# A change to a kernel

A Trainium2 kernel in raw Bass. Each change is traced through the code before it is run; then its result is given, and at the end why.

## The inputs

From the reference program:

~~~python
kernel_name = 'mk_sandwich_d1_jaxref_r4_96e569'
~~~

The reference program's inputs, by name, type and shape:

~~~text
L0_attn_hidden_states: float32 [16, 512, 512]
L0_attn_Wq: float32 [512, 512]
L0_attn_bq: float32 [512]
L0_attn_Wk: float32 [512, 512]
L0_attn_bk: float32 [512]
L0_attn_Wv: float32 [512, 512]
L0_attn_bv: float32 [512]
L0_attn_Wo: float32 [512, 512]
L0_attn_bo: float32 [512]
L0_ffn_gate_w: float32 [1408, 512]
L0_ffn_up_w: float32 [1408, 512]
L0_ffn_down_w: float32 [512, 1408]
L0_ffn_gate_s: float32 [1408]
L0_ffn_up_s: float32 [1408]
L0_ffn_down_s: float32 [512]
~~~

## The kernel

This version passes the check below. Parts that the changes do not touch are left out, as marked.

~~~python
from contextlib import ExitStack
import numpy as np
import concourse.bass as bass
from concourse import mybir
F32 = mybir.dt.float32
F16 = mybir.dt.float16
I32 = mybir.dt.int32
ALU = mybir.AluOpType
ACT = mybir.ActivationFunctionType
AX = mybir.AxisListType
RMAX = bass.bass_isa.ReduceOp.max
P = 128
NB, T, C = 16, 512, 512
# ... lines 14 to 21 left out
NG = H // HG
SLOT = 64
SHIFT_UNIT = 32768.0
NU = 5
def held(engine, value):
    return value if isinstance(value, int) else engine.to_reg(value)
def wait_if_any(engine, semaphore, value):
    if not isinstance(value, int) or value > 0:
        engine.wait_ge(semaphore, value)
# ... lines 31 to 38 left out
def attention_phase(nc, x, wT, bias_row, bias_columns, rope_cos, rope_sin, slots, weighed, recips, x1):
    ctx = ExitStack()
    with ctx:
        def sb(name, shape, dt=F32):
            return ctx.enter_context(nc.sbuf_tensor(name, shape, dt))
        def pb(name, shape, dt=F32):
            return ctx.enter_context(nc.psum_tensor(name, shape, dt))
        def sem(name):
            return ctx.enter_context(nc.semaphore(name))
        w_hi = sb("w_hi", [P, 4, NC, C], F16)
        w_lo = sb("w_lo", [P, 4, NC, C], F16)
        bias_sb = sb("bias_sb", [P, C])
        bias_columns_sb = sb("bias_columns_sb", [P, 4, NC])
        bias_qk = sb("bias_qk", [P, 2, NC])
        bias_v = sb("bias_v", [P, NC])
        cos_sb = sb("cos_sb", [P, T])
        sin_sb = sb("sin_sb", [P, T])
        ident = sb("ident", [P, P])
        ident16 = sb("ident16", [P, P], F16)
        causal = sb("causal", [P, T])
        neg_half = sb("neg_half", [P, NT])
        largest = sb("largest", [P, 8])
        largest_all = sb("largest_all", [P, 4])
        power = sb("power", [P, 4])
        scale = sb("scale", [P, 4])
        unscale = sb("unscale", [P, 4])
        exp_scale = sb("exp_scale", [P, 1])
        out_unscale = sb("out_unscale", [P, 1])
        xn = sb("xn", [P, NT, C])
        xr = sb("xr", [P, NT, C])
        xT_hi = sb("xT_hi", [P, 2, NC, T], F16)
        xT_lo = sb("xT_lo", [P, 2, NC, T], F16)
        aT_hi = sb("aT_hi", [P, NC + 2, T], F16)
        aT_lo = sb("aT_lo", [P, NC + 2, T], F16)
        biased = sb("biased", [P, 2, T])
        turned = sb("turned", [P, T])
        roped = sb("roped", [P, 2, T])
        half = sb("half", [P, 2, 2, T], F16)
        qT = sb("qT", [P, NC, 4, T], F16)
        kT = sb("kT", [P, NC, 4, T], F16)
        vs = sb("vs", [P, NC, NT, 8, 32])
        probs = sb("probs", [P, 2, NU, 2, T])
        staged = probs[:, :, :, :, :].rearrange("p b u j t -> p (b u j t)")[:, 0:4 * NC * C].rearrange(
            "p (n c o) -> p n c o", n=4, c=NC)
# ... lines 83 to 89 stand in the diff
        sums = sb("sums", [P, 8 * T // P])
        y = sb("projected", [P, NT, C])
        stats = sb("stats", [P, NT, 6])
        mv = sb("mv", [P, NT, 2])
        var = sb("var", [P, NT])
        rstd = sb("rstd", [P, NT])
        minus_mean = sb("minus_mean", [P, NT])
        offset = sb("offset", [P, NT])
        stats1 = sb("stats1", [P, NT, 6])
        mv1 = sb("mv1", [P, NT, 2])
        var1 = sb("var1", [P, NT])
        rstd1 = sb("rstd1", [P, NT])
        minus_mean1 = sb("minus_mean1", [P, NT])
        offset1 = sb("offset1", [P, NT])
        mx = pb("mx", [P, 4, T])
        ts = pb("ts", [P, 2, T])
        xb = pb("xb", [P, 2, T])
        xb16 = xb[:, :, :].bitcast(F16)
        weights_in = [sem(f"weights_in{n}") for n in range(4)]
        padding = sem("padding")
        pads_out = sem("pads_out")
        weights_hi = sem("weights_hi")
        tables_in = sem("tables_in")
        consts = sem("consts")
        largest_ready = sem("largest_ready")
        largest_reduced = sem("largest_reduced")
        setup_step = sem("setup_step")
        setup_done = sem("setup_done")
        x_in = sem("x_in")
        xr_in = sem("xr_in")
        x1_out = sem("x1_out")
        ln1_step = sem("ln1_step")
        var_ready = sem("var_ready")
        rstd_ready = sem("rstd_ready")
        offset_ready = sem("offset_ready")
        xn_ready = sem("xn_ready")
        xT_full = sem("xT_full")
        xT_hi_done = sem("xT_hi_done")
# ... lines 128 to 141 left out
        mx_full = sem("mx_full")
        mx_read = sem("mx_read")
        shift_step = sem("shift_step")
        shift_ready = sem("shift_ready")
        shift_full = sem("shift_full")
        shift_read = sem("shift_read")
        shift_in = sem("shift_in")
        ts_full = sem("ts_full")
        ts_read = sem("ts_read")
        masked = sem("masked")
        av_full = sem("av_full")
        oT_ready = sem("oT_ready")
        weighed_out = sem("weighed_out")
        sums_in = sem("sums_in")
        recip_done = sem("recip_done")
        recips_out = sem("recips_out")
        averaged_in = sem("averaged_in")
        averaged_done = sem("averaged_done")
        aT_hi_done = sem("aT_hi_done")
        aT_ready = sem("aT_ready")
        out_full = sem("out_full")
        out_read = sem("out_read")
        out_step = sem("out_step")
        var1_ready = sem("var1_ready")
        rstd1_ready = sem("rstd1_ready")
        offset1_ready = sem("offset1_ready")
        projected_normed = sem("projected_normed")
        x1_ready = sem("x1_ready")
        SCALES_AT = 2 + SCALE_STEPS
        ROWS_OF = (slice(DH, DH + SLOT), slice(0, SLOT))
        SHIFT_ROWS = slice(SLOT - 2, SLOT + 2)
        NS = NG * NU
        AHEAD = 2 * NU
        QUERIES_OF_UNIT = (((0, 3, 0),), ((1, 3, 0),), ((0, 2, 0), (0, 0, 3 * P)), ((1, 2, 0), (1, 0, 3 * P)),
                           ((0, 1, 0), (1, 1, 2 * P)))
        KEYS_OF_UNIT = (((0, 0, 0),), ((1, 0, 0),), ((0, 1, 0), (0, 3, 3 * P)), ((1, 1, 0), (1, 3, 3 * P)),
                        ((0, 2, 0), (1, 2, 2 * P)))
        PLACE_OF_KEYS = {(pair, kt): (u, at) for u in range(NU) for pair, kt, at in KEYS_OF_UNIT[u]}
# ... lines 180 to 186 stand in the diff
        WEIGHTS_BEFORE = {("qk", 0): 1, ("qk", 1): 2, ("v", 0): 4}
# ... lines 188 to 199 stand in the diff
                          (("av", (g - 1) % NG, (g - 1) // NG), 1 - r)]
            if TURNED[g]:
                BANK_USES.append((TURNED[g], r))
                r = 1 - r
            BANK_USES.append((V_OR_OUT[g], r))
            r = 1 - r
        USE_AT = {(kind, n): k for k, ((kind, n, _), _) in enumerate(BANK_USES)}
        def bank_of(kind, n):
            return BANK_USES[USE_AT[kind, n]][1]
        FREED_BY = {"qk": ((cosine_done, 8),), "v": ((v_read, NC),), "out": ((out_read, NT),),
                    "s": ((shift_read, NG),), "av": ((oT_ready, NG),), "x": ((xT_ready, NC),)}
        def exists(i):
            return not isinstance(i, int) or 0 <= i < NB
        def in_turn(kind, seq):
            return exists(seq) and not (kind == "x" and isinstance(seq, int) and seq == 0)
        def wait_for_bank(pe, i, kind, n):
            at = USE_AT[kind, n]
            bank = BANK_USES[at][1]
            for back in range(1, 2 * len(BANK_USES)):
                (was, m, owner), used = BANK_USES[(at - back) % len(BANK_USES)]
                seq = i + (at - back) // len(BANK_USES) + owner
                if used == bank and i + (at - back) // len(BANK_USES) >= -1 and in_turn(was, seq):
                    for semaphore, per in FREED_BY[was]:
                        pe.wait_ge(semaphore, per * seq + m + 1)
                    return
        block = ctx.enter_context(nc.Block())
        @block.sync
        def _(sp):
            sp.dma_start(xn[:, :, :], x[0, :, :, :]).then_inc(x_in, 16)
            for n in range(4):
                sp.dma_start(staged[:, n, :, :], wT[n]).then_inc(weights_in[n], 16)
            sp.dma_start(bias_sb[:, :], bias_row).then_inc(tables_in, 16)
            sp.dma_start(bias_columns_sb[:, :, :], bias_columns).then_inc(tables_in, 16)
            sp.dma_start(cos_sb[:, :], rope_cos).then_inc(tables_in, 16)
            sp.dma_start(sin_sb[:, :], rope_sin).then_inc(tables_in, 16)
            sp.dma_start(xr[:, :, :], x[0, :, :, :]).then_inc(xr_in, 16)
            sp.wait_ge(padding, 4)
            for n in range(2):
                for first in (0, SLOT):
                    sp.dma_start(slots[n, :, first:first + DH, :].rearrange("jp r t -> r jp t"),
                                 half[0:DH, n, 0:1, :].broadcast_to([DH, 8, T])).then_inc(pads_out, 16)
            def send_slots(i, n):
                ct, which = divmod(n, 2)
                b = n % 2
                halved, fetched = held(sp, 8 * i + n + 1), held(sp, 32 * (NC * i + ct))
                sp.wait_ge(qk_lo, halved)
                wait_if_any(sp, k_in if which else q_in, fetched)
                rows = slots[which, :, DH:SLOT, :].rearrange("jp (e d s) t -> e jp d (s t)", e=2, s=3)
                both_at, high_at = ((slice(0, 2 * T), slice(2 * T, 3 * T)), (slice(T, 3 * T), slice(0, T)))[which]
                for e in range(2):
                    part = slice(64 * e, 64 * e + 64)
                    sp.dma_start(rows[e][:, :, both_at], half[part, b, :, :]).then_inc(slots_out, 16)
                    sp.dma_start(rows[e][:, :, high_at], half[part, b, 0, :]).then_inc(slots_out, 16)
            def fetch_slots(i, n):
                ct, which = divmod(n, 2)
                dst, arrived = ((qT, q_in), (kT, k_in))[which]
                sp.wait_ge(slots_out, 64 * (8 * i + n + 1))
                if isinstance(i, int) and i == 0 and n < 2:
                    sp.wait_ge(pads_out, 64)
                for j in range(2):
# ... lines 260 to 271 stand in the diff
                wait_if_any(sp, averaged_in, fetched)
                sp.dma_start(weighed[g // 2, g % 2, :, :], oT[:, :]).then_inc(weighed_out, 16)
            def fetch_sums(i, c):
                written = held(sp, 16 * (NC * i + c))
                sp.wait_ge(weighed_out, 16 * (NG * i + 2 * c + 2))
                wait_if_any(sp, recips_out, written)
                heads = weighed[c, :, :, :].rearrange("g (h r) t -> (g h) r t", r=32)
                sp.dma_start(sums[:, :], heads[:, DH, :].rearrange("h (a k) -> h a k", k=8 * T // P)).then_inc(sums_in, 16)
            def send_recips(i, c):
                divided, fetched = held(sp, NC * i + c + 1), held(sp, 32 * (NC * (i - 1) + c + 1))
                sp.wait_ge(recip_done, divided)
                wait_if_any(sp, averaged_in, fetched)
                sp.dma_start(recips[c], sums[:, :]).then_inc(recips_out, 16)
            def fetch_weighed(i, c):
                consumed = held(sp, NC * i + c)
                sp.wait_ge(recips_out, 16 * (NC * i + c + 1))
                wait_if_any(sp, aT_ready, consumed)
                heads = weighed[c, :, :, :].rearrange("g (h r) t -> (g h) r t", r=32)
                of_head = recips[c].rearrange("(h o a) k -> h o (a k)", h=8, o=1)
                sp.dma_start(spread[:, :], of_head.broadcast_to([8, DH, T])).then_inc(averaged_in, 16)
                sp.dma_start(averaged[:, :], heads[:, 0:DH, :]).then_inc(averaged_in, 16)
            def body(i):
                for s in range(NS):
                    g, u = divmod(s, NU)
                    n, owner = QUERIES_KEYS[g - 1]
                    owner += (g - 1) // NG
                    if u == 4 and exists(i + (g - 1) // NG):
# ... lines 299 to 314 stand in the diff
                        c, of = FETCHED[g]
                        if exists(i + of):
                            fetch_weighed(i + of, c)
# ... lines 318 to 327 stand in the diff
            body(0)
            body(1)
            with sp.Fori(2, NB - 2) as i:
                body(i)
            body(NB - 2)
            body(NB - 1)
            body(NB)
            body(NB + 1)
            sp.wait_ge(x1_out, 16 * NB)
        @block.gpsimd
        def _(pool):
            nc.gpsimd.memset(ident[:, :], 0.0).then_inc(consts, 1)
            nc.gpsimd.memset(ident16[:, :], 0.0).then_inc(consts, 1)
            nc.gpsimd.memset(causal[:, :], 0.0).then_inc(consts, 1)
            nc.gpsimd.memset(neg_half[:, :], -0.5).then_inc(consts, 1)
            pool.wait_ge(consts, 4)
            for m in (ident, ident16):
                nc.gpsimd.affine_select(out=m[:, :], in_=m[:, :], compare_op=ALU.not_equal, fill=1.0, base=0,
                                        pattern=[[-1, P]], channel_multiplier=1).then_inc(consts, 1)
            tri = causal[:, T - P:T]
            nc.gpsimd.affine_select(out=tri, in_=tri, compare_op=ALU.is_ge, fill=-1e38, base=0,
                                    pattern=[[-1, P]], channel_multiplier=1).then_inc(consts, 1)
            nc.gpsimd.memset(half[:, 0, 0, :], 0.0).then_inc(padding, 1)
            nc.gpsimd.memset(half[:, 1, 0, :], SHIFT_UNIT).then_inc(padding, 1)
            for ct in range(NC):
                nc.gpsimd.memset(vs[:, ct, :, :, DH + 1:32], 0.0)
                last = nc.gpsimd.memset(vs[:, ct, :, :, DH:DH + 1], 1.0)
            last.then_inc(padding, 2)
            def inverse_root(i, ready, v, out, done, minus_mean, offset, offset_done):
                pool.wait_ge(ready, i + 1)
                nc.gpsimd.tensor_tensor(out, v, neg_half[:, :], ALU.pow).then_inc(done, 1)
                pool.wait_ge(done, i + 1)
                nc.gpsimd.tensor_tensor(offset, minus_mean, out, ALU.mult).then_inc(offset_done, 1)
                return offset_done, i + 1
            def turn(i, n, before):
                b = n % 2
                pool.wait_ge(*before)
                pool.wait_ge(biased_ready, 8 * i + n + 1)
                nc.gpsimd.tensor_tensor(turned[0:64, :], biased[64:P, b, :], sin_sb[64:P, :], ALU.mult).then_inc(turn_step, 1)
                pool.wait_ge(turn_step, 8 * i + n + 1)
                nc.gpsimd.tensor_tensor(turned[64:P, :], biased[0:64, b, :], sin_sb[0:64, :], ALU.mult).then_inc(turned_done, 1)
                pool.wait_ge(turned_done, 8 * i + n + 1)
            def add_turned(i, n):
                b = n % 2
                pool.wait_ge(cosine_done, 8 * i + n + 1)
                nc.gpsimd.tensor_tensor(roped[:, b, :], roped[:, b, :], turned[:, :], ALU.add).then_inc(roped_done, 1)
                return roped_done, 8 * i + n + 1
            def mask(i, g, m):
                b = g % 2
                exps_done = held(pool, NS * i + NU * g + (2, 4, 4, 5)[m])
                pool.wait_ge(consts, 7)
                pool.wait_ge(ts_read, exps_done)
                first, end, step, at = ((0, 2, T, 0), (2, 4, T, 0), (2, 4, T, 3 * P), (4, 5, 2 * P, 0))[m]
                d = probs[:, b, first:end, :, :].rearrange("p u j t -> p (u j t)").rearrange(
                    "p (n t) -> p n t", t=step)[:, :, at:at + P]
                nc.gpsimd.affine_select(out=d, in_=d, compare_op=ALU.is_ge, fill=0.0, base=0,
                                        pattern=[[0, HG], [1, P]], channel_multiplier=-1).then_inc(masked, 1)
                return masked, NT * (NG * i + g) + m + 1
# ... lines 386 to 397 stand in the diff
                pool.wait_ge(averaged_in, 32 * (NC * i + c + 1))
                nc.gpsimd.tensor_tensor(averaged[:, :], averaged[:, :], spread[:, :], ALU.mult).then_inc(averaged_done, 1)
                return averaged_done, NC * i + c + 1
            def residual(i, t):
                if t == 0:
                    pool.wait_ge(xr_in, 16 * (i + 1))
                pool.wait_ge(projected_normed, NT * i + t + 1)
                nc.gpsimd.tensor_tensor(xr[:, t, :], xr[:, t, :], y[:, t, :], ALU.add).then_inc(x1_ready, 1)
                return x1_ready, NT * i + t + 1
            def body(i, before=None):
                for s in range(NS):
                    g, u = divmod(s, NU)
                    n, owner = QUERIES_KEYS[g]
                    ahead, due = divmod(s + AHEAD - NU, NS)
                    if u == 0 and exists(i + ahead):
                        before = shift_of_maxima(i + ahead, due // NU)
                    if u == 0 and exists(i + (g - 1) // NG):
                        before = mask(i + (g - 1) // NG, (g - 1) % NG, 3)
                    if u == 2 and exists(i + owner):
                        turn(i + owner, n, before)
                        before = add_turned(i + owner, n)
                    if u == 1 and g in AVERAGED:
                        c, of = AVERAGED[g]
                        if exists(i + of):
                            before = average(i + of, c)
                    if u == 4 and exists(i):
                        for m in range(3):
                            before = mask(i, g, m)
                    if s == ROOT_AT and exists(i + 2):
                        before = inverse_root(i + 2, var_ready, var[:, :], rstd[:, :], rstd_ready,
                                              minus_mean[:, :], offset[:, :], offset_ready)
                    if s == ROOT1_AT and exists(i - 2):
                        before = inverse_root(i - 2, var1_ready, var1[:, :], rstd1[:, :], rstd1_ready,
                                              minus_mean1[:, :], offset1[:, :], offset1_ready)
                    if exists(i - 2):
                        for t in RESIDUAL_AT.get(s, ()):
                            before = residual(i - 2, t)
            inverse_root(0, var_ready, var[:, :], rstd[:, :], rstd_ready,
# ... lines 436 to 448 left out
        def _(act):
            def high_of_x(i, c, bank):
                act.wait_ge(xT_full, NC * i + c + 1)
                nc.scalar.activation(xT_hi[:, i % 2, c, :], xb[:, bank, :], ACT.Copy).then_inc(xT_hi_done, 1)
            def high_of_attention(i, c):
                act.wait_ge(averaged_done, NC * i + c + 1)
                if c >= 2:
                    wait_if_any(act, out_full, NT * i)
                nc.scalar.activation(aT_hi[:, (NC * i + c) % (NC + 2), :], averaged[:, :], ACT.Identity,
                                     bias=bias_v[:, c:c + 1]).then_inc(aT_hi_done, 1)
            def read_v(i, ct):
                act.wait_ge(v_full, NC * i + ct + 1)
                nc.scalar.activation(vs[:, ct, :, :, 0:DH],
                                     xb[:, bank_of("v", ct), :].rearrange("p (t h d) -> p t h d", t=NT, h=8),
                                     ACT.Copy).then_inc(v_read, 1)
            def normalise_x(i, t):
                if t == 0:
                    act.wait_ge(offset_ready, i + 1)
                nc.scalar.activation(xn[:, t, :], xn[:, t, :], ACT.Identity, bias=offset[:, t:t + 1],
                                     scale=rstd[:, t:t + 1]).then_inc(xn_ready, 1)
            def normalise_projected(i, t):
                if t == 0:
                    act.wait_ge(offset1_ready, i + 1)
                nc.scalar.activation(y[:, t, :], y[:, t, :], ACT.Identity, bias=offset1[:, t:t + 1],
                                     scale=rstd1[:, t:t + 1]).then_inc(projected_normed, 1)
            def add_bias(i, n):
                ct, which = divmod(n, 2)
                act.wait_ge(qk_full, 8 * i + n + 1)
                nc.scalar.activation(biased[:, n % 2, :], xb[:, bank_of("qk", n), :], ACT.Identity,
                                     bias=bias_qk[:, which, ct:ct + 1]).then_inc(biased_ready, 1)
            def high_of_roped(i, n):
                if isinstance(i, int) and i == 0 and n < 2:
                    act.wait_ge(pads_out, 64)
                wait_if_any(act, slots_out, 64 * (8 * i + n - 1))
                act.wait_ge(roped_done, 8 * i + n + 1)
                nc.scalar.activation(half[:, n % 2, 0, :], roped[:, n % 2, :], ACT.Copy).then_inc(qk_hi, 1)
            def exponential(i, g, u):
                if u == 0:
                    wait_if_any(act, av_full, NG * i + g - 1)
                act.wait_ge(ts_full, NS * i + NU * g + u + 1)
# ... lines 489 to 497 stand in the diff
                nc.scalar.activation(oT[:, :], xb[:, bank_of("av", g), :], ACT.Copy).then_inc(oT_ready, 1)
            def body(i):
                for s in range(NS):
                    g, u = divmod(s, NU)
                    n, owner = QUERIES_KEYS[g]
                    if u == 2:
                        if exists(i + (g + 1) // NG):
                            read_shift(i + (g + 1) // NG, (g + 1) % NG)
                        if exists(i + owner):
                            add_bias(i + owner, n)
                    if u == 0:
                        kind, ct, of = V_OR_OUT[g - 1]
                        of += (g - 1) // NG
                        if kind == "v" and exists(i + of):
                            read_v(i + of, ct)
                    if u == 3:
                        if exists(i + (g - 1) // NG):
                            read_weighed(i + (g - 1) // NG, (g - 1) % NG)
                        if TURNED[g]:
                            kind, c, of = TURNED[g]
                            if in_turn(kind, i + of):
                                high_of_x(i + of, c, bank_of(kind, c))
                    if exists(i):
                        exponential(i, g, u)
                    if u == 4 and exists(i + owner):
                        high_of_roped(i + owner, n)
                    if u == 3 and g in AVERAGED:
                        c, of = AVERAGED[g]
                        if exists(i + of):
                            high_of_attention(i + of, c)
                    if exists(i + 2):
                        for t in NORMALISE_AT.get(s, ()):
                            normalise_x(i + 2, t)
                    if exists(i - 2):
                        for t in NORMALISE1_AT.get(s, ()):
                            normalise_projected(i - 2, t)
            for t in range(NT):
                normalise_x(0, t)
# ... lines 536 to 538 left out
            for n in range(4):
                nc.scalar.activation(w_hi[:, n, :, :], staged[:, n, :, :], ACT.Copy,
# ... lines 541 to 551 left out
        def _(dve):
# ... lines 553 to 582 left out
            def await_step(step_semaphore, value, stats_next=False):
                done = held(dve, value)
# ... lines 585 to 587 left out
            def statistics_of_x(i, t):
                arrived = held(dve, 16 * (i + 1))
# ... lines 590 to 592 left out
            def variance_of_x(i):
                await_step(ln1_step, (NT + 1) * i + NT, True)
                for t in range(NT):
                    last = nc.vector.bn_aggr(mv[:, t, :], stats[:, t, :])
                last.then_inc(ln1_step, 1)
                await_step(ln1_step, (NT + 1) * (i + 1))
                nc.vector.tensor_scalar(minus_mean[:, :], mv[:, :, 0], -1.0, None, ALU.mult)
                nc.vector.tensor_scalar(var[:, :], mv[:, :, 1], EPS, None, ALU.add).then_inc(var_ready, 1)
            def low_of_x(i, c, bank):
                dve.wait_ge(xT_hi_done, NC * i + c + 1)
                nc.vector.tensor_tensor(xT_lo[:, i % 2, c, :], xb[:, bank, :], xT_hi[:, i % 2, c, :],
                                        ALU.subtract).then_inc(xT_ready, 1)
            def reciprocal_of_sums(i, c):
                dve.wait_ge(sums_in, 16 * (NC * i + c + 1))
                nc.vector.reciprocal(sums[:, :], sums[:, :]).then_inc(recip_done, 1)
            def low_of_attention(i, c):
                dve.wait_ge(aT_hi_done, NC * i + c + 1)
                place = (NC * i + c) % (NC + 2)
                nc.vector.scalar_tensor_tensor(aT_lo[:, place, :], averaged[:, :], bias_v[:, c:c + 1], aT_hi[:, place, :],
                                               ALU.add, ALU.subtract).then_inc(aT_ready, 1)
            def cosine(i, n):
                ct, which = divmod(n, 2)
                wait_if_any(dve, qk_lo, 8 * i + n - 1)
                dve.wait_ge(biased_ready, 8 * i + n + 1)
                nc.vector.scalar_tensor_tensor(roped[:, n % 2, :], xb[:, bank_of("qk", n), :], bias_qk[:, which, ct:ct + 1],
                                               cos_sb[:, :], ALU.add, ALU.mult).then_inc(cosine_done, 1)
            def low_of_roped(i, n):
                dve.wait_ge(qk_hi, 8 * i + n + 1)
                nc.vector.tensor_tensor(half[:, n % 2, 1, :], roped[:, n % 2, :], half[:, n % 2, 0, :],
                                        ALU.subtract).then_inc(qk_lo, 1)
            def maxima(i, n):
                g, u = divmod(n, NU)
                filled, shifted = held(dve, NS * i + n + 1), held(dve, NG * i + g - 1)
                dve.wait_ge(consts, 7)
                if u == 0:
                    wait_if_any(dve, shift_ready, shifted)
                dve.wait_ge(mx_full, filled)
                for pair, qt, at in QUERIES_OF_UNIT[u]:
                    for j in range(2):
# ... lines 632 to 638 stand in the diff
                if t == 0:
                    wait_if_any(dve, x1_ready, NT * i)
                nc.vector.scalar_tensor_tensor(y[:, t, :], xb[:, bank_of("out", t), :], out_unscale[:, 0:1],
                                               bias_sb[:, :], ALU.mult, ALU.add).then_inc(out_read, 1)
            def statistics_of_projected(i, t):
                await_step(out_read, NT * i + t + 1, True)
                nc.vector.bn_stats(stats1[:, t, :], y[:, t, :]).then_inc(out_step, 1)
            def variance_of_projected(i):
                await_step(out_step, (NT + 1) * i + NT, True)
                for t in range(NT):
                    last = nc.vector.bn_aggr(mv1[:, t, :], stats1[:, t, :])
                last.then_inc(out_step, 1)
                await_step(out_step, (NT + 1) * (i + 1))
                nc.vector.tensor_scalar(minus_mean1[:, :], mv1[:, :, 0], -1.0, None, ALU.mult)
                nc.vector.tensor_scalar(var1[:, :], mv1[:, :, 1], EPS, None, ALU.add).then_inc(var1_ready, 1)
            def body(i):
                for s in range(NS):
                    g, u = divmod(s, NU)
                    if u == 0:
                        kind, n, owner = V_OR_OUT[g - 1]
                        owner += (g - 1) // NG
                        if kind == "out" and exists(i + owner):
                            bias_of_projected(i + owner, n)
                    if u == 4 and g in AVERAGED:
                        c, of = AVERAGED[g]
                        if exists(i + of):
                            low_of_attention(i + of, c)
                    if u == 4 and TURNED[g]:
                        kind, c, owner = TURNED[g]
                        if in_turn(kind, i + owner):
                            low_of_x(i + owner, c, bank_of(kind, c))
                    ahead, n = divmod(s + AHEAD, NS)
                    if u == 2 and exists(i + QUERIES_KEYS[g][1]):
                        cosine(i + QUERIES_KEYS[g][1], QUERIES_KEYS[g][0])
                    if exists(i + ahead):
                        maxima(i + ahead, n)
                    if u == 4 and g in SUMS_AT:
                        c, of = SUMS_AT[g]
# ... lines 677 to 703 left out
            low_of_x(0, 1, 1)
            largest_weight(2)
            largest_weight(3)
            scale_weights()
            low_of_x(0, 2, 0)
            low_of_x(0, 3, 1)
            low_of_weight(0)
            low_of_weight(1)
            body(-1)
            dve.wait_ge(setup_done, 4)
            body(0)
            for i in range(1, NB - 2):
                body(i)
            body(NB - 2)
            body(NB - 1)
            body(NB)
            body(NB + 1)
        @block.tensor
        def _(pe):
            def three_products(out, a_hi, a_lo, b_hi, b_lo, first, last):
                nc.tensor.matmul(out, a_hi, b_hi, start=first, stop=False)
                nc.tensor.matmul(out, a_hi, b_lo, start=False, stop=False)
                return nc.tensor.matmul(out, a_lo, b_hi, start=False, stop=last)
            def maxima(i, n):
                g, u = divmod(n, NU)
                ct = g // 2
                if u == 0 and g % 2 == 0:
                    pe.wait_ge(q_in, 32 * (NC * i + ct + 1))
                    pe.wait_ge(k_in, 32 * (NC * i + ct + 1))
                wait_if_any(pe, mx_read, NS * i + n - 1)
                for pair, qt, at in QUERIES_OF_UNIT[u]:
                    for j in range(2):
                        rows, p = slice(SLOT * j, SLOT * (j + 1)), 2 * (g % 2) + pair
                        last = nc.tensor.matmul(mx[:, 2 * (n % 2) + j, at:at + P * (qt + 1)],
                                                qT[rows, ct, p, P * qt:P * (qt + 1)],
                                                kT[rows, ct, p, 0:P * (qt + 1)], start=True, stop=True)
                last.then_inc(mx_full, 1)
            def transposed_scores(i, n):
# ... lines 742 to 748 stand in the diff
                        rows, p = slice(SLOT * j, SLOT * (j + 1)), 2 * (g % 2) + pair
                        last = nc.tensor.matmul(ts[:, j, at:at + T - P * kt], kT[rows, ct, p, P * kt:P * (kt + 1)],
                                                qT[rows, ct, p, P * kt:T], start=True, stop=True)
                last.then_inc(ts_full, 1)
            def weigh(i, g):
                bank = xb[:, bank_of("av", g), :]
                pe.wait_ge(masked, NT * (NG * i + g + 1))
                if g % 2 == 0:
                    pe.wait_ge(v_read, NC * i + g // 2 + 1)
                wait_for_bank(pe, i + (g + 1) // NG, "av", g)
                for kt in range(NT):
                    for h in range(HG):
                        pair, j = divmod(h, 2)
                        u, at = PLACE_OF_KEYS[pair, kt]
                        last = nc.tensor.matmul(bank[32 * h:32 * h + 32, P * kt:T], vs[:, g // 2, kt, HG * (g % 2) + h, :],
                                                probs[:, g % 2, u, j, at:at + T - P * kt], start=kt == 0,
                                                stop=kt == NT - 1, tile_position=(0, 32 * h), skip_group_check=True)
                last.then_inc(av_full, 1)
            def turn_shift(i, g):
                bank = bank_of("s", g)
                wait_for_bank(pe, i - (g == 0), "s", g)
                pe.wait_ge(shift_ready, NG * i + g + 1)
                for t in range(NT):
                    last = nc.tensor.transpose(xb16[0:8, bank, P * t:P * (t + 1)],
                                               shift[:, t, :, :, :].rearrange("p j a l -> p (j a l)"), ident16[:, :])
                last.then_inc(shift_full, 1)
            def turn_x(i, c, bank):
                if c == 0:
                    pe.wait_ge(xn_ready, NT * (i + 1))
                for t in range(NT):
                    last = nc.tensor.transpose(xb[:, bank, P * t:P * (t + 1)], xn[:, t, P * c:P * (c + 1)], ident[:, :])
                last.then_inc(xT_full, 1)
            def project_queries_keys(i, n, owner, part):
                ct, which = divmod(n, 2)
                seq, cols, out = i + owner, slice(P * ct, P * (ct + 1)), xb[:, bank_of("qk", n), :]
                if part == 0:
                    wait_for_bank(pe, i, "qk", n)
                    if seq == 0 and ("qk", n) in WEIGHTS_BEFORE:
# ... lines 787 to 794 left out
            def project_v(i, ct, owner, part):
                seq, cols, out = i + owner, slice(P * ct, P * (ct + 1)), xb[:, bank_of("v", ct), :]
# ... lines 797 to 800 left out
                for t in (2 * part, 2 * part + 1):
                    rows = slice(P * t, P * (t + 1))
# ... lines 803 to 807 left out
            def project_out(i, t, owner, part):
                seq, cols, out = i + owner, slice(P * t, P * (t + 1)), xb[:, bank_of("out", t), :]
# ... lines 810 to 819 left out
            def body(i):
                for s in range(NS):
# ... lines 822 to 832 left out
                    if u == 2:
                        if exists(i + (g - 1) // NG):
                            weigh(i + (g - 1) // NG, (g - 1) % NG)
                        if TURNED[g]:
                            kind, c, owner = TURNED[g]
                            if in_turn(kind, i + owner):
                                wait_for_bank(pe, i, kind, c)
                                turn_x(i + owner, c, bank_of(kind, c))
# ... lines 841 to 858 left out
def ffn_phase(nc, x1, gateT, upT, downT, gate_s, up_s, down_s, out):
    ctx = ExitStack()
    with ctx:
        def sb(name, shape, dt=F32):
            return ctx.enter_context(nc.sbuf_tensor(name, shape, dt))
# ... lines 864 to 868 left out
        gate_hi = sb("gate_hi", [P, NC, INTER], F16)
        gate_lo = sb("gate_lo", [P, NC, INTER], F16)
        up_hi = sb("up_hi", [P, NC, INTER], F16)
        up_lo = sb("up_lo", [P, NC, INTER], F16)
        down_hi = sb("down_hi", [P, NI, C], F16)
        down_lo = sb("down_lo", [P, NI, C], F16)
# ... lines 875 to 891 left out
        xT_hi = sb("f_xT_hi", [P, NC, T], F16)
        xT_lo = sb("f_xT_lo", [P, NC, T], F16)
        silu = sb("silu", [P, 2, T])
        hidden = sb("hidden", [P, 2, T])
        hid_hi = sb("hid_hi", [P, 3, T], F16)
        hid_lo = sb("hid_lo", [P, 3, T], F16)
# ... lines 898 to 988 left out
        def _(act):
            def high_of_x(i, channel_tiles):
                for c in channel_tiles:
                    act.wait_ge(xT_full, NC * i + c + 1)
                    nc.scalar.activation(xT_hi[:, c, :], gu[:, X_BANK[c], :], ACT.Copy).then_inc(hiT_done, 1)
            def sequence(i, last):
# ... lines 995 to 1000 left out
                for b in range(NI):
# ... lines 1002 to 1005 left out
                    nc.scalar.activation(hid_hi[:, b % 3, :], hidden[:, b % 2, :], ACT.Copy).then_inc(hid_hi_done, 1)
# ... lines 1007 to 1010 left out
            for n in (1, 2):
                nc.scalar.activation(high[n][:, :, :], raw[n][:, :, :], ACT.Copy,
                                     scale=scale[:, n:n + 1]).then_inc(weights_hi, 1)
            for n in range(3):
                act.wait_ge(weights_lo, n + 1)
                nc.scalar.activation(raw[n][:, :, :], low[n][:, :, :], ACT.Abs,
                                     accum_out=rest[:, n:n + 1]).then_inc(rest_ready, 1)
# ... lines 1018 to 1023 left out
        def _(dve):
# ... lines 1025 to 1060 left out
            def await_step(step_semaphore, value, stats_next=False):
                done = held(dve, value)
# ... lines 1063 to 1065 left out
            def variance_of_x(i):
# ... lines 1067 to 1075 left out
                nc.vector.tensor_scalar(var[:, :], mv[:, :, 1], EPS, None, ALU.add).then_inc(var_ready, 1)
# ... lines 1077 to 1082 left out
            def finish(i, part):
# ... lines 1084 to 1093 left out
                elif part == 2:
# ... lines 1095 to 1099 left out
                    nc.vector.tensor_scalar(var1[:, :], mv1[:, :, 1], EPS, None, ALU.add).then_inc(var1_ready, 1)
# ... lines 1101 to 1106 left out
                else:
                    await_step(end_step, 3 * i + 3)
                    dve.wait_ge(xr_in, 16 * (i + 1))
                    nc.vector.tensor_tensor(xr[:, :, :], xr[:, :, :], y[:, :, :], ALU.add).then_inc(out_ready, 1)
# ... lines 1111 to 1151 left out
        def _(pe):
# ... lines 1153 to 1160 left out
            def sequence(i, with_rest, last_sequence):
                def inner(hi, lo, b, bank):
                    cols = slice(P * b, P * (b + 1))
# ... lines 1164 to 1171 left out
                def project_down(b):
# ... lines 1173 to 1175 left out
                    for t in range(NT):
                        rows = slice(P * t, P * (t + 1))
# ... lines 1178 to 1225 left out
def kernel(**inputs):
# ... lines 1227 to 1251 left out
    slots = nc.dram_tensor("slots", (2, 8, SLOT + DH, T), F16, kind="Internal").ap()
# ... lines 1253 to 1259 left out
~~~

## The check

Each version is built for the chip and then run in the instruction-level simulator with its race detector on. The run must end, and the outputs must be finite and agree with the reference within bounds. A version can fail by a data race, a semaphore race, a deadlock, NaN or inf, wrong values, a read of memory that it has not written, or a refusal by the build. The simulator fills memory that was never written with NaN and refuses most reads of bytes that still belong to an earlier tile.

## Change 1, to the kernel above

~~~diff
--- before.py
+++ after.py
@@ -83,7 +83,7 @@
         row_max = sb("row_max", [P, 2, NT, 2, 2])
         row_shift = sb("row_shift", [P, NT, 2, 2])
         shift = sb("shift", [P, NT, 2, 2, 2], F16)
-        shift_rows = sb("shift_rows", [P, 2, T], F16)
+        shift_rows = sb("shift_rows", [8, 2, T], F16)
         oT = sb("oT", [P, T])
         averaged = sb("averaged", [P, T])
         spread = sb("spread", [P, T])
@@ -180,7 +180,7 @@
         QUERIES_KEYS = [((g - 2) % NG, (g - 2) // NG + 1) for g in range(NG)]
         V_OR_OUT = (("v", 1, 0), ("v", 2, 0), ("v", 3, 0), ("v", 0, 1), ("out", 0, -1), ("out", 1, -1), ("out", 2, -1),
                     ("out", 3, -1))
-        TURNED = (("x", 2, 1), ("x", 3, 1), None, None, ("x", 0, 2), None, ("x", 1, 2), None)
+        TURNED = (("x", 2, 1), ("x", 3, 1), None, None, None, ("x", 0, 2), None, ("x", 1, 2))
         SUMS_AT = {1: (3, -1), 3: (0, 0), 5: (1, 0), 7: (2, 0)}
         FETCHED = {0: (2, -1), 2: (3, -1), 4: (0, 0), 6: (1, 0)}
         AVERAGED = {1: (2, -1), 3: (3, -1), 5: (0, 0), 7: (1, 0)}
@@ -188,12 +188,12 @@
         STATISTICS_AT = {15: (0, 1), 16: (2, 3)}
         VARIANCE_AT = 16
         ROOT_AT = 17
-        NORMALISE_AT = {19: (0,), 20: (1, 2), 21: (3,)}
+        NORMALISE_AT = {21: (0,), 23: (1,), 25: (2,), 26: (3,)}
         STATISTICS1_AT = {26: (0, -1), 31: (1, -1), 36: (2, -1), 1: (3, -2)}
         VARIANCE1_AT = 1
         ROOT1_AT = 1
-        NORMALISE1_AT = {5: (0,), 6: (1,), 9: (2,), 10: (3,)}
-        RESIDUAL_AT = {6: (0, 1), 11: (2, 3)}
+        NORMALISE1_AT = {6: (0,), 11: (1,), 13: (2,), 16: (3,)}
+        RESIDUAL_AT = {10: (0,), 20: (1,), 21: (2,), 30: (3,)}
         BANK_USES, r = [], 0
         for g in range(NG):
             BANK_USES += [(("qk",) + QUERIES_KEYS[g], r), (("s", (g + 1) % NG, (g + 1) // NG), 1 - r),
@@ -260,12 +260,11 @@
                     sp.dma_start(dst[SLOT * j:SLOT * (j + 1), ct, :, :],
                                  slots[which, 4 * j:4 * j + 4, ROWS_OF[j], :].rearrange("p r t -> r p t")).then_inc(arrived, 16)
             def place_shift(i, g):
-                turned_rows, placed = held(sp, NG * i + g + 1), held(sp, 32 * (NG * i + g))
+                turned_rows, placed = held(sp, NG * i + g + 1), held(sp, 16 * (NG * i + g))
                 sp.wait_ge(shift_read, turned_rows)
                 wait_if_any(sp, shift_in, placed)
-                for pair in range(2):
-                    sp.dma_start(qT[SHIFT_ROWS, g // 2, 2 * (g % 2) + pair, :],
-                                 shift_rows[4 * pair:4 * pair + 4, g % 2, :]).then_inc(shift_in, 16)
+                pairs = slice(2 * (g % 2), 2 * (g % 2) + 2)
+                sp.dma_start(qT[SHIFT_ROWS, g // 2, pairs, :], shift_rows[:, g % 2, :]).then_inc(shift_in, 16)
             def send_weighed(i, g):
                 ready, fetched = held(sp, NG * i + g + 1), held(sp, 32 * (NC * (i - 1) + g // 2 + 1))
                 sp.wait_ge(oT_ready, ready)
@@ -299,16 +298,16 @@
                         send_weighed(i + (g - 1) // NG, (g - 1) % NG)
                     if u == 1 and exists(i + owner):
                         send_slots(i + owner, n)
-                    if u == 1 and g in SUMS_AT:
+                    if u == 2 and exists(i + (g + 1) // NG):
+                        place_shift(i + (g + 1) // NG, (g + 1) % NG)
+                    if u == 2 and g in SUMS_AT:
                         c, of = SUMS_AT[g]
                         if exists(i + of):
                             fetch_sums(i + of, c)
-                    if u == 1 and g in FETCHED:
+                    if u == 2 and g in FETCHED:
                         c, of = FETCHED[g]
                         if exists(i + of):
                             send_recips(i + of, c)
-                    if u == 2 and exists(i + (g + 1) // NG):
-                        place_shift(i + (g + 1) // NG, (g + 1) % NG)
                     if u == 3 and exists(i + owner):
                         fetch_slots(i + owner, n)
                     if u == 3 and g in FETCHED:
@@ -318,10 +317,10 @@
                     if s == 9 and exists(i + 2):
                         sp.wait_ge(xT_full, NC * (i + 2))
                         sp.dma_start(xn[:, :, :], x[i + 2, :, :, :]).then_inc(x_in, 16)
-                    if s == 14 and exists(i - 2):
+                    if s == 34 and exists(i - 2):
                         sp.wait_ge(x1_ready, NT * (i - 1))
                         sp.dma_start(x1[i - 2, :, :, :], xr[:, :, :]).then_inc(x1_out, 16)
-                    if s == 19 and exists(i - 2) and exists(i - 1):
+                    if s == 39 and exists(i - 2) and exists(i - 1):
                         sp.wait_ge(x1_out, 16 * (i - 1))
                         sp.dma_start(xr[:, :, :], x[i - 1, :, :, :]).then_inc(xr_in, 16)
             body(-1)
@@ -386,12 +385,12 @@
             def shift_of_maxima(i, g):
                 pool.wait_ge(mx_read, NS * i + NU * (g + 1))
                 wait_if_any(pool, shift_full, NG * i + g)
-                nc.gpsimd.tensor_scalar(shift[:, :, :, :, 0], row_max[:, g % 2, :, :, :], -1.0 / SHIFT_UNIT, None,
+                nc.gpsimd.tensor_scalar(shift[:, :, :, 0, :], row_max[:, g % 2, :, :, :], -1.0 / SHIFT_UNIT, None,
                                         ALU.mult).then_inc(shift_step, 1)
                 nc.gpsimd.tensor_scalar(row_shift[:, :, :, :], row_max[:, g % 2, :, :, :], -1.0 / SHIFT_UNIT, None,
                                         ALU.mult).then_inc(shift_step, 1)
                 pool.wait_ge(shift_step, 2 * (NG * i + g + 1))
-                nc.gpsimd.tensor_tensor(shift[:, :, :, :, 1], row_shift[:, :, :, :], shift[:, :, :, :, 0],
+                nc.gpsimd.tensor_tensor(shift[:, :, :, 1, :], row_shift[:, :, :, :], shift[:, :, :, 0, :],
                                         ALU.subtract).then_inc(shift_ready, 1)
                 return shift_ready, NG * i + g + 1
             def average(i, c):
@@ -489,9 +488,9 @@
                 nc.scalar.activation(probs[:, g % 2, u, :, :], ts[:, :, :], ACT.Exp,
                                      scale=exp_scale[:, 0:1]).then_inc(ts_read, 1)
             def read_shift(i, g):
-                wait_if_any(act, shift_in, 32 * (NG * i + g - 1))
+                wait_if_any(act, shift_in, 16 * (NG * i + g - 1))
                 act.wait_ge(shift_full, NG * i + g + 1)
-                nc.scalar.activation(shift_rows[0:8, g % 2, :], xb16[0:8, bank_of("s", g), 0:T], ACT.Copy).then_inc(shift_read, 1)
+                nc.scalar.activation(shift_rows[:, g % 2, :], xb16[0:8, bank_of("s", g), 0:T], ACT.Copy).then_inc(shift_read, 1)
             def read_weighed(i, g):
                 wait_if_any(act, weighed_out, 16 * (NG * i + g))
                 act.wait_ge(av_full, NG * i + g + 1)
@@ -632,7 +631,7 @@
                         scores = mx[:, 2 * (n % 2) + j, at:at + P * (qt + 1)]
                         last = nc.vector.tensor_tensor_reduce(
                             out=scores, in0=scores, in1=causal[:, T - P * (qt + 1):T], scale=1.0, scalar=-3e38,
-                            op0=ALU.add, op1=ALU.max, accum_out=row_max[:, g % 2, qt, pair, j:j + 1])
+                            op0=ALU.add, op1=ALU.max, accum_out=row_max[:, g % 2, qt, j, pair:pair + 1])
                 last.then_inc(mx_read, 1)
             def bias_of_projected(i, t):
                 dve.wait_ge(out_full, NT * i + t + 1)
@@ -742,7 +741,7 @@
                 g, u = divmod(n, NU)
                 ct = g // 2
                 if u == 0:
-                    pe.wait_ge(shift_in, 32 * (NG * i + g + 1))
+                    pe.wait_ge(shift_in, 16 * (NG * i + g + 1))
                 wait_if_any(pe, ts_read, NS * i + n)
                 for pair, kt, at in KEYS_OF_UNIT[u]:
                     for j in range(2):
~~~

### Trace

1. The diff, in order.
   - `shift_rows` becomes `[8, 2, T]`.
   - `TURNED` moves x0 from g=4 to g=5 and x1 from g=6 to g=7, which reshapes `BANK_USES` over the two `xb` banks.
   - `NORMALISE_AT`, `NORMALISE1_AT` and `RESIDUAL_AT` get later steps (`xn`, `y`, `xr`; `xn_ready`, `projected_normed`, `x1_ready`).
   - `place_shift` issues one DMA, so `shift_in` counts 16 per group.
   - In SP's body, `fetch_sums` and `send_recips` move to u=2, after `place_shift`.
   - The x1 store moves from s=14 to s=34, and the `xr` reload from s=19 to s=39.
   - `shift` is now laid out as (t, j, hi/lo, pair).
   - `read_shift` and the PE wait use 16.
   - `row_max` is written as (qt, j, pair).

2. Does the single DMA put each row where the two put it before? The transpose flattens `shift[:, t]` as (j, l, pair), giving source row 4j + 2l + pair. The destination `qT[SHIFT_ROWS, g // 2, pairs, :]` walks row r = 2j + l from partition 62, then pair, then t, giving 2r + pair = 4j + 2l + pair. Previously row 4·pair + 2j + l went to partition 62 + 2j + l of its pair, the same place. Both sides hold 4·2·512 = 8·512 elements. The unequal views resemble `averaged[:, :]` against `heads[:, 0:DH, :]`, and the partition is dim 0 on each side. The placement agrees.

3. Are the two `shift` halves and `row_max` consistent? `accum_out=row_max[:, g % 2, qt, j, pair:pair + 1]` stores (j, pair). `shift[:, :, :, 0, :]` has axes (t, j, pair), matching `row_max[:, g % 2, :, :, :]` and `row_shift`. All eight columns are written before `shift_ready`. `shift_rows[:, g % 2, :]` now names eight partitions, all written by ScalarE from `xb16[0:8, ...]`.

4. Semaphore `shift_in`: each group adds 16. PE waits 16·(NG·i+g+1), `place_shift` waits 16·(NG·i+g) and `read_shift` 16·(NG·i+g−1). All three changed together. Every wait is the full total of the DMAs issued up to that point, as the Trainium skill's DMA page asks (only the full 16 means all data landed). This closes.

5. Banks, by hand: r starts at 0. Turned groups 0, 1, 5, 7 restore r and groups 2, 3, 4, 6 flip it. Entering r by group is 0,0,0,1,0,1,1,0, and r is 0 after g=7, so the period still closes. For x0 in g=5 the bank is 1. The nearest earlier use of it is qk3, so PE waits `cosine_done` 8·seq+4, which DVE supplies at s=27 once it gets there. For x1 in g=7 the bank is 0, and qk6 of the next body waits its `xT_ready`, supplied at s=39. No conflict shows.

6. Does `xn` arrive in time? ScalarE normalises at s=21, 23, 25, 26. PE turns x0 at s=27 and x1 at s=37, then x2 at s=2 and x3 at s=7 of the next body. SP reloads at s=9 behind `xT_full` NC·(i+2), after all four. `xT_hi[:, i % 2]` is overwritten after PE's last reads of the older sequence (v3, queued at g=2), and `xT_full` comes later on PE, whose matmuls complete in order. That path is ordered.

7. SP at u=2: `fetch_sums(i, 1)` at g=5 wants four `weighed_out` groups, and group 3 was sent at s=24. `send_recips(i, 1)` at g=6 wants `recip_done`, from DVE at u=4 of g=5. `fetch_weighed` follows at u=3. No wait among these points forward on its own.

8. Output path: who needs the residual, and when? In body i DVE reaches `V_OR_OUT[g - 1]` at g=5, u=0, s=25, which is ("out", 0, −1). It calls `bias_of_projected(i − 1, 0)`. That runs `wait_if_any(dve, x1_ready, NT * i)` with its own i equal to the sequence, so x1_ready ≥ 4·(i−1). Body 1 has sequence 0, value 0, no wait. Body 2 has sequence 1, so x1_ready ≥ 4.

9. Who raises `x1_ready` to 4? Only `residual(0, t)`, run by the Pool when i − 2 = 0, so in body 2. The steps were {6: (0, 1), 11: (2, 3)}, all before s=25. Now they are 10, 20, 21 and 30. By s=25 the Pool can have issued t = 0, 1, 2, giving `x1_ready` = 3. The fourth is at s=30. Can the Pool reach s=30 while DVE stands at s=25?

10. Pool, body 2, from s=25.
    - s=25: `shift_of_maxima` with (25+5)//5 = 6 waits `mx_read` 40·2+35. DVE's s=24 handles n=34, so this is met. `mask(2, 4, 3)` needs ScalarE's exponential of s=24, which can be met.
    - s=26: `average(2, 0)` depends on SP's s=23 fetch.
    - s=27 (g=5, u=2): `QUERIES_KEYS[5]` = (3, 1), so `turn(3, 3)` and then `add_turned(3, 3)`, which does `pool.wait_ge(cosine_done, 8 * i + n + 1)` = 28.

11. Who supplies `cosine_done` = 28? DVE's `cosine(3, 3)`, in body 2 at s=27 under `u == 2`. DVE's program puts s=25 first and its queue is in order, so `cosine(3, 3)` is not issued until `x1_ready` is 4. The loop is: DVE s=25 waits Pool s=30; Pool s=27 waits DVE s=27. Neither can go round the other.

12. Could something break the loop? No other printed line increments `x1_ready`, and `cosine_done` is incremented only in `cosine`. The first 27 steps offer no other call with n=3 for sequence 3. `out_full` comes from PE and does not help. DVE's body 2 is a static Python iteration; the left-out lines around the Pool's outer loop do not alter its body's order. The cycle holds on every schedule.

13. Remaining: the x1 store at s=34 waits `x1_ready` NT·(i−1), and the `xr` reload at s=39 waits the store. They are ordered after s=30, with `xr_in` ready for the next body's s=10. They are sound but never reached in body 2.

14. Weighing: the layout, counts and bank moves close. The one fault is certain: from body 2 DVE waits for a fourth residual that the Pool places behind an addition needing DVE's later cosine. Bodies −1 to 1 show no earlier failure. The forecast is a hang.

Verdict before the run: it deadlocks (chance of passing: 3 in 100).

### Result

The version deadlocked.

~~~text
DeadlockException: Deadlock detected!
simulate(): machine quiescent with 11 timeline(s) still parked — deadlock:
  Core 0: DVE waits for PL, PL waits for ACT, ACT waits for PE, PE waits for DVE.
  The program has branches, so an instruction said to be still to come may never run.
  Core 0: DVE is stuck at I-9184 (TensorScalarPtr, kernel.py:640): x1_ready (Sem164) is 3 and must be >= 4. PL I-1749 (TensorTensor, kernel.py:404) would add 1, but comes 16 instructions after I-1724, where PL is stuck; 60 more instructions would add to it.
  Core 0: PL is stuck at I-1724 (TensorTensor, kernel.py:365): biased_ready (Sem125) is 27 and must be >= 28. ACT I-5405 (Activation, kernel.py:476) would add 1, but comes 1 instruction after I-5403, where ACT is stuck; 100 more instructions would add to it.
  Core 0: ACT is stuck at I-5403 (Activation, kernel.py:493): shift_full (Sem141) is 22 and must be >= 23. PE I-16176 (Matmult, kernel.py:771) would add 1, but comes 4 instructions after I-16172, where PE is stuck; 105 
~~~

## Trying a fix

Steps 9 to 11 found the loop: `x1_ready` stays at 3 of 4. The printed stop is slightly earlier: the Pool stands in `turn` on `biased_ready` 27 of 28, before `add_turned`. The message is cut after PE. The fourth residual must precede s=25.

~~~diff
--- before.py
+++ after.py
@@ -194,5 +194,5 @@
         ROOT1_AT = 1
         NORMALISE1_AT = {6: (0,), 11: (1,), 13: (2,), 16: (3,)}
-        RESIDUAL_AT = {10: (0,), 20: (1,), 21: (2,), 30: (3,)}
+        RESIDUAL_AT = {10: (0,), 20: (1,), 21: (2, 3)}
         BANK_USES, r = [], 0
         for g in range(NG):
~~~

At s=21 the Pool needs `projected_normed` from ScalarE's s=16 and nothing from DVE's s=25, so `x1_ready` reaches 4 before the Pool's `turn` at s=27. The count per sequence stays four, in the same order, and the store at s=34 still follows. The single shift DMA and moved banks ran in early bodies without a reported race, but their values and the later bodies remain unproved. Chance of passing: 87 in 100.

The patched version passed the check.

The pass confirms that the fourth residual's place was the fault. "The fourth residual must precede s=25" is too strong: the Pool parked at s=27, past s=25 and s=26, while DVE stood at s=25, so those steps were open to it too. The patch cures the cycle. It gives up only the late fourth residual; s=22 is another place. The patched version was not run on a chip.

## Why change 1 failed

The rule that decides the case is in the code: each engine's program is in order and waits for a semaphore value, so an increment placed behind a wait on the stopped engine never comes. The kernel before the change has the same DVE wait; its residuals at s=6 and s=11 protected it. A chip would hang too: the Trainium skill's page on debugging hangs names unsatisfiable semaphore waits as a cause (not run).

The trace in hindsight. Steps 8 to 11 decided it. Step 4 is false in one clause: `read_shift` does not wait for the full total issued, since it leaves out group g−1's DMA. That is safe because `place_shift` issues that DMA only once all earlier ones have landed. Step 10 passes over the earlier wait inside `turn`, where the Pool really parked. The printed loop goes on from there: ScalarE stands in `read_shift` of group 6, one instruction before the `add_bias` that would raise `biased_ready`, and waits for PE's `turn_shift`. PE waits for DVE; by the printed bank table that wait is for the `out_read` of DVE's s=25, because bank 0 holds out0 just before that shift. The loop through `cosine_done` in step 11 also exists in the code but lies behind it. Step 6 leans on left-out PE body lines for the order of the v3 matmuls. The patched version ran to the end with the new `shift` layout, the single DMA, the moved banks and the store and reload of step 13 in place, and no second fault showed; no run tested any of these alone.

To carry over. When a schedule table moves a producer later in its engine's in-order program, find the consumer's wait that counts its increment, and check that nothing the producer's engine waits on before it depends, directly or through other engines or shared PSUM banks, on what the consumer does after that wait.
